# A change to a kernel

A Trainium2 kernel in raw Bass. Each change is traced through the code before it is run; then its result is given, and at the end why.

## The inputs

From the reference program:

~~~python
kernel_name = 'mk_adj_ffn_d2_adj_r2_99be3e'
~~~

The reference program's inputs, by name, type and shape:

~~~text
x: float32 [32, 256, 128]
adj: float32 [256, 256]
L0_gnn_bias_in: float32 [256, 128]
L0_gnn_bias_out: float32 [256, 128]
L0_gnn_gate_w_in: float32 [128, 1]
L0_gnn_gate_b_in: float32 [256, 1]
L0_gnn_gate_w_out: float32 [128, 1]
L0_gnn_gate_b_out: float32 [256, 1]
L0_gnn_loop_gate: float32 [128, 1]
L0_ffn_W1: float32 [128, 512]
L0_ffn_b1: float32 [512]
L0_ffn_Wg: float32 [512, 8]
L0_ffn_bg: float32 [8]
L0_ffn_Wd: float32 [8, 512, 128]
L0_ffn_bd: float32 [8, 128]
L1_gnn_Wg0: float32 [128, 128]
L1_gnn_bg0: float32 [128]
L1_gnn_Wg1: float32 [128, 128]
L1_gnn_bg1: float32 [128]
L1_gnn_Wih: float32 [4, 512, 128]
L1_gnn_Whh: float32 [4, 512, 128]
L1_gnn_bih: float32 [4, 512]
L1_gnn_bhh: float32 [4, 512]
L1_ffn_router_w: float32 [8, 128]
L1_ffn_w1: float32 [8, 341, 128]
L1_ffn_w2: float32 [8, 128, 341]
L1_ffn_w3: float32 [8, 341, 128]
~~~

## The kernel

This version passes the check below. Parts that the changes do not touch are left out, as marked.

~~~python
from contextlib import ExitStack, contextmanager
import concourse.bass as bass
from concourse import mybir
P = 128
F32 = mybir.dt.float32
I32 = mybir.dt.int32
U32 = mybir.dt.uint32
ALU = mybir.AluOpType
ACT = mybir.ActivationFunctionType
AX_X = mybir.AxisListType.X
PE_ENGINE = mybir.EngineType.PE
DVE_ENGINE = mybir.EngineType.DVE
# ... lines 13 to 16 left out
BANK = 512
QUAD = 32
# ... lines 19 to 35 left out
def build(nc, x, adj_t, bias_io, gate_w, gate_b, w1, b1, wg, bg, wd, bd, g0_w, g0_b, g1_w, g1_b, wih_t, whh_t, bih, bhh,
          router_t, up_t, down_t, out):
    TOK, D = x.shape
    NTILE = TOK // P
    N = adj_t.shape[0]
    MC = N // P
# ... lines 42 to 44 left out
    UP = up_t.shape[2] // 2
    KU = -(-UP // P)
    HC = UP // KU
    MAX_SKIP = wih_t.shape[0]
    GATES = 4
    assert D == P and E == 8 and MC == 2 and MAX_SKIP == 4 and HC * KU == UP
    HALVES = 2
    NH = NTILE // HALVES
    NSLOT0 = NTILE + E
    PARTS = ((0, 3 * NH // 4), (3 * NH // 4, 3 * NH // 2), (3 * NH // 2, NTILE))
    KNOWN0 = ((3 * NH // 4 - E + 1) // 4 * 4, (3 * NH // 2 - 2 * (E - 1)) // 4 * 4)
    OPEN0 = KNOWN0[1]
    CLOSED1 = 2 * NTILE
    NS = CLOSED1 + E
    BATCHES = ((0, NH), (NH, NH + NH // 2), (NH + NH // 2, NTILE))
# ... lines 60 to 63 left out
    with ExitStack() as ctx:
        def sb(name, shape, dt=F32):
            return ctx.enter_context(nc.sbuf_tensor("sb_" + name, shape, dt))
        def sem(name):
            return ctx.enter_context(nc.semaphore(name))
# ... lines 69 to 74 left out
        X = sb("X", [P, NTILE, D])
        R1 = sb("R1", [P, NH * DR + NH * D])
        R2 = sb("R2", [P, NTILE * D])
        R3 = sb("R3", [P, 6 * BANK])
        XN = R1[:, 0:NTILE * D].rearrange("p (t d) -> p t d", d=D)
# ... lines 80 to 83 left out
        ident = sb("ident", [P, P])
        before = sb("before", [P, P])
# ... lines 86 to 92 left out
        pair_row = sb("pair_row", [P, NTILE])
# ... lines 94 to 118 left out
        ST = sb("ST", [P, NTILE, 6])
        MEAN = sb("MEAN", [P, NTILE])
        RSTD = sb("RSTD", [P, NTILE])
        ln_t = sb("ln_t", [P, 4, NTILE])
        ln_i = sb("ln_i", [P, NTILE], I32)
        ln_p = sb("ln_p", [P, 4, NTILE // 2])
        ln_pi = sb("ln_pi", [P, NTILE // 2], I32)
        minus_half = sb("minus_half", [P, 8])
        LG = sb("LG", [P, NTILE, E])
        NMR = sb("NMR", [P, NTILE])
        GT = sb("GT", [P, NTILE])
        dest_i = sb("dest_i", [P, 2, NTILE], I32)
        tile_e = sb("tile_e", [P, max(NSLOT0, NS)], I32)
        slot_k = sb("slot_k", [P, NS])
        slot_gate = sb("slot_gate", [P, NS])
        slot_row = sb("slot_row", [P, NS], I32)
        pause_p = sb("pause_p", [P, 1])
        bank = [ctx.enter_context(nc.psum_tensor(f"bank{i}", [P, BANK], F32)) for i in range(8)]
        def view(region, at, *shape):
# ... lines 138 to 141 left out
            v = region[:, at:at + n]
# ... lines 143 to 147 left out
        x_in = [sem(f"x_in{i}") for i in range(NX)]
        wa_in, wb_in, w_in = sem("wa_in"), sem("wb_in"), sem("w_in")
        up_in = sem("up_in")
        const_ready = sem("const_ready")
        zero_ready = sem("zero_ready")
        zeroed = sem("zeroed")
# ... lines 154 to 172 left out
        NA = NTILE // 8
        z_xn, z_xn2, z_tr, z_xt, z_z, z_zb, z_th, z_s, z_us = (
            sem("z_" + n) for n in "normed normed_act transposed copied products zbias tanh gate gate_sum".split())
        a_st, a_ln, a_mixed, a_mul, a_c2, a_c3, a_qs, a_t1, a_x, a_st2 = (
            sem("a_" + n) for n in "stats rstd mixed scaled gated_out gated_loop sum_step summed done stats2".split())
        a_rstd = sem("a_rstd_pool")
        LN_BATCHES = ((0, 1), (1, 2), (2, 5), (5, 8))
        z_xn3 = sem("z_normed_pool")
        LATE = NA // HALVES
        GATE_BATCHES = ((0, 1), (1, 2), (2, 4), (4, 6), (6, 8))
        z_pc, z_lg = sem("z_parts_copied"), sem("z_gates_transposed")
        def batch_of(g, batches):
            return [g < end for first, end in batches].index(True)
        zb, th, sg = (view(R3, 4 * BANK + i * 3 * NTILE, NTILE, 3) for i in range(3))
        us = view(R3, 4 * BANK + 9 * NTILE, NTILE)
# ... lines 188 to 193 left out
        row_sums, bga_ready = sem("row_sums"), sem("bga_ready")
        dve_step = sem("dve_step")
        pool_step = sem("pool_step")
# ... lines 197 to 202 left out
        def route_sems(tag, hidden):
            return RouteSems(*(None if n in ("hidden", "gelu") and not hidden else sem(f"{tag}_{n}") for n in (
# ... lines 205 to 207 left out
        rd_xn_dve = sem("d1_normed_dve")
        b1_part, b1_part_sb, b1_sum = sem("b1_partial"), sem("b1_partial_sb"), sem("b1_summed")
        NG = NTILE // 4
# ... lines 211 to 214 left out
        class RouteSpace:
            def __init__(self, region, at, region2=None, at2=0, nt=NH):
                n = E * nt
                if region2 is None:
                    region2, at2 = region, at + 4 * n
                self.oh = [view(region, at + k * n, E, nt) for k in range(2)]
                self.mask, self.tot = (view(region, at + k * n, E, nt) for k in (2, 3))
                self.cum, self.rank, self.w1, self.w2 = (view(region2, at2 + k * n, E, nt) for k in range(4))
                self.tables = region[:, at:at + 4 * n]
                self.exps = self.oh[1]
        space = {(0, b): RouteSpace(R2, 2 * KH * BANK, nt=hi - lo) for b, (lo, hi) in enumerate(PARTS)}
# ... lines 226 to 241 left out
        s_scat = {l: [sem(f"{'bd'[l]}_scattered{h}") for h in range(3)] for l in range(2)}
        s_gath = [sem(f"b_gathered{i}") for i in range(NX)]
        b2_in = [sem("b2_in0"), sem("b2_in1")]
        b2_tr, b2_xt, b2_h, b2_act, b2_y, b2_yo = (sem("b2_" + n) for n in "tr xt h act y yo".split())
        r2 = HiddenSems(b2_tr, b2_xt, b2_h, b2_act, b2_y)
        b2_out = [sem("b2_out0"), sem("b2_out1")]
        NB2 = NSLOT0 // 4
        B2_READY = (KNOWN0[0] // 4, KNOWN0[1] // 4)
        GATHERS = ((0, 3 * NH // 4, B2_READY[1] + E // 4), (3 * NH // 4, NH, 3 * NH // 8 + E // 4), (NH, NTILE, NB2))
# ... lines 251 to 254 left out
        b3_x, b3_t = sem("b3_x"), sem("b3_t")
        c1_xn, c1_ax, c1_axc, c1_h, c1_hb, c1_hr, c1_z, c1_zc, c1_g, c1_f = (
            sem("g_" + n) for n in "normed mixed mixed_sb h0 h0_biased h0_relu z1 z1_sb h1 done".split())
# ... lines 258 to 263 left out
        l_x, l_g, l_act, l_ig, l_fc, l_c, l_tc, l_h = (sem("l_" + n) for n in "x g act ig fc c tc h".split())
# ... lines 265 to 268 left out
        t_tr, t_x, t_ln, t_rstd = (sem("t_" + n) for n in "transposed added stats rstd".split())
# ... lines 270 to 275 left out
        LG_AT = {i + 1: g for i, g in R_AT.items()}
# ... lines 277 to 279 left out
        ND2 = NS // 8
        D3_GROUPS = (READY[1] + 1, 3 * NH // 8 + 1, ND2)
        D3_ADDS = (17, 15, 13, 11, 9, 7, 5, 3)
        ROWS_ON_ACT = 52
        d2_in = [sem("d2_in0"), sem("d2_in1")]
        d2_tr, d2_xt, d2_h, d2_silu, d2_m, d2_y, d2_yo = (
            sem("d2_" + n) for n in "tr xt h silu m y yo".split())
        d2_w = sem("d2_w")
        d2_meta, d2_meta_step = sem("d2_meta"), sem("d2_meta_step")
        RING = 7
        d2_out = [sem(f"d2_out{i}") for i in range(RING)]
        sl = [view(R3, u * KU * P, KU * P) for u in range(2)]
        hm = [view(R3, (2 + u) * KU * P, KU * P) for u in range(2)]
        first_w = [xn[0][:, :, :].rearrange("p t d -> p (t d)")[:, 0:2 * UP]]
        first_w += [view(R2, j * 8 * D, 2 * UP) for j in range(1, 4)]
        lstm_w = [w[:, :, :].rearrange("p s n -> p (s n)") for w in (wih_sb, whh_sb)]
        later_w = [lstm_w[j // 2][:, j % 2 * 2 * UP:(j % 2 + 1) * 2 * UP] for j in range(4)]
        NW = len(first_w)
        def weights_of(i):
            return first_w[i] if i < NW else later_w[i % NW]
# ... lines 300 to 310 stand in the diff
        lstm_steps = []
        for p, parts in ((1, 8), (2, 4), (3, 4), (4, 2)):
            nw = N // p
            edges = [nw * i // parts for i in range(parts + 1)]
            for i in range(0, parts, 2):
                for t in range(p):
                    for s in range(2):
                        lstm_steps.append((p, t, s, edges[i + s], edges[i + s + 1] - edges[i + s]))
        NL = len(lstm_steps)
        assert all(cw * GH <= BANK for p, t, s, w0, cw in lstm_steps)
        SCATTER_STEP = 13
        def nodes_of(half, p, t, w0, cw):
            first = w0 * p + t
            return F[half][:, first:first + (cw - 1) * p + 1:p, :]
        def gates_of(t):
            return (0, 2, 1, 3) if t > 0 else (0, 2, 3)
        gates_before, sums_before = [0], [0]
# ... lines 328 to 336 left out
        def sweep(eng, first, end, body, ahead=2, more=False, behind=1):
# ... lines 338 to 347 left out
        def run_pairs(eng, first, end, body):
            at = first
            if at % 2:
                body(at, at // 2, 1)
                at += 1
            n = (end - at) // 2
            with eng.Fori(0, n) as h:
                for j in range(2):
                    body(2 * h + (at + j), h + at // 2, j)
            if (end - at) % 2:
# ... lines 358 to 361 left out
        def turns(eng, half, body):
            straight = 1 if half == 0 else 0
            if straight:
                body(0, 0)
            with eng.Fori(0, NGH // 2 - straight) as h:
                h0 = h + straight
                body(2 * h + (2 * straight + half * NGH), h0)
# ... lines 369 to 373 left out
        def _(sp):
            for g in range(NX):
                sp.dma_start(X[:, 8 * g:8 * g + 8, :],
                             x.rearrange("(t p) d -> p t d", p=P)[:, 8 * g:8 * g + 8, :]).then_inc(x_in[g], 16)
                if g == 0:
                    for dst, src in loads_a:
                        sp.dma_start(dst, src).then_inc(wa_in, 16)
            for dst, src in loads_b:
                sp.dma_start(dst, src).then_inc(wb_in, 16)
            for dst, src in loads_w:
                sp.dma_start(dst, src).then_inc(w_in, 16)
            sp.wait_ge(zero_ready, 1)
            sp.wait_ge(w_in, W_ALL)
            for rows in (sorted_in, expert_in):
                zv = rows.rearrange("(p n) d -> p (n d)", p=P)
                n = zv.shape[1]
                for i in range(0, n, ZW):
                    sp.dma_start(zv[:, i:min(i + ZW, n)], zero[:, 0:min(ZW, n - i)]).then_inc(zeroed, 16)
            def rows_of(rows, g, n):
                return rows[bass.ds(g * (n * P), n * P), :].rearrange("(t p) d -> p t d", p=P)
            def b2_store(g, k, u):
                sp.wait_ge(b2_yo, g + 1)
                sp.dma_start(rows_of(sorted_out, g, 4), yb[u]).then_inc(b2_out[u], 16)
            def b2_load(g, u):
                if not known_below(g, 2):
                    sp.wait_ge(b2_tr, g - 1)
                sp.dma_start(xs[u][:, 0:4, :], rows_of(sorted_in, g, 4)).then_inc(b2_in[u], 16)
# ... lines 401 to 403 left out
            sp.wait_ge(s_scat[0][0], 16 * (PARTS[0][1] - PARTS[0][0]))
            sp.wait_ge(a_t1, NA)
            b2_load(0, 0)
            b2_load(1, 1)
            run_pairs(sp, 2, B2_READY[0], b2_both)
            sp.wait_ge(s_scat[0][1], 16 * (PARTS[1][1] - PARTS[1][0]))
            run_pairs(sp, B2_READY[0], B2_READY[1], b2_both)
            sp.wait_ge(s_scat[0][2], 16 * (PARTS[2][1] - PARTS[2][0]))
            run_pairs(sp, B2_READY[1], NB2, b2_both)
            for g in range(NB2 - 2, NB2):
                b2_store(g, g // 2, g % 2)
            sp.wait_ge(b2_y, NB2)
            sp.wait_ge(b2_yo, NB2)
            dv = down_sb.rearrange("p (e k d) -> p e k d", k=KU, d=D)
            for k in range(KU):
                sp.dma_start(dv[0:HC, :, k, :],
                             down_t[:, k * HC:(k + 1) * HC, :].rearrange("e p d -> p e d")).then_inc(up_in, 16)
            sp.wait_ge(l_h, 1)
            for e in range(E):
                sp.dma_start(up_sb[:, e * 2 * UP:(e + 1) * 2 * UP], up_t[e, :, :]).then_inc(up_in, 16)
            def d2_load(g):
                u = g % 2
                if g >= 2:
                    sp.wait_ge(d2_tr, 2 * (g - 1))
                    sp.wait_ge(d2_meta, g - 1)
                sp.dma_start(xe[u], rows_of(expert_in, GROUPS[g], 8)).then_inc(d2_in[u], 16)
            home = expert_out[PADS:PADS + 2 * TOK, :].rearrange("(p t k) d -> p t k d", p=P, k=2)
            def d3_ready(b):
                sp.wait_ge(s_scat[1][1], 16 * NH)
                sp.wait_ge(s_scat[1][2], 16 * NH)
                for i in range(RING):
                    sp.wait_ge(d2_out[i], 128 * len(range(i, D3_GROUPS[b], RING)))
                if b > 0:
                    sp.wait_ge(d3_x, 2 * b * (NF // 2))
            def d3_load(b):
                d3_ready(b)
                for i in D3_OF[b]:
                    d3_block(i)
            def d3_block(i):
                t0, n = D3_BLOCKS[i]
                sp.dma_start(both[i], home[:, t0:t0 + n, :, :]).then_inc(y_in[i], 16)
# ... lines 445 to 451 stand in the diff
            d2_load(0)
            d2_load(1)
            for g in range(2, ND2):
                if g in READY:
                    sp.wait_ge(s_scat[1][1 + READY.index(g)], 16 * NH)
                d2_load(g)
            d3_load(0)
            d3_load(1)
            d3_store(0)
            d3_store(1)
            d3_load(2)
            d3_store(2)
            sp.wait_ge(out_sem, 16 * len(D3_BLOCKS))
        @block.gpsimd
        def _(pool):
            def step(ins):
# ... lines 468 to 471 left out
            step(pool.memset(ident[:, :], 0.0))
            step(pool.affine_select(out=ident[:, :], in_=ident[:, :], compare_op=ALU.not_equal, fill=1.0, base=0,
# ... lines 474 to 483 left out
            pool.iota(pair_row[:, :], [[2, NTILE]], base=PADS, channel_multiplier=2 * NTILE, allow_small_or_imprecise_dtypes=True)
# ... lines 485 to 520 left out
            for g in range(1, NA):
# ... lines 522 to 528 left out
                for t in range(8 * g, 8 * g + 8):
                    ins = pool.tensor_scalar(XN[:, t, :], X[:, t, :], MEAN[:, t:t + 1], RSTD[:, t:t + 1],
# ... lines 531 to 535 left out
            def pause():
                step(pool.memset(pause_p[:, :], 0.0))
# ... lines 538 to 582 left out
            def rows_home(i):
                pool.wait_ge(d2_yo, i + 1)
                pool.indirect_dma_start(
                    out=expert_out, out_offset=bass.IndirectOffsetOnAxis(ap=slot_row[:, i:i + 1], axis=0),
                    in_=yd[i // 8 % RING][:, i % 8, :], in_offset=None).then_inc(d2_out[i // 8 % RING], 16)
# ... lines 588 to 598 left out
                for i in range(2 * (hi - lo)):
                    t, k = lo + i // 2, i % 2
                    pool.wait_ge(d2_h, IN_AT[b - 1] + 5 * i // 8)
                    pool.indirect_dma_start(
                        out=expert_in, out_offset=bass.IndirectOffsetOnAxis(ap=dest_i[:, k, t:t + 1], axis=0),
                        in_=XR[:, t - NH, :], in_offset=None).then_inc(s_scat[1][b], 16)
            for k in range(NGH // 2):
                t_finish(0, k, 2)
            scatter_d()
            for i in range(HOME_FIRST):
                if i in LN_AT:
                    t_finish(1, LN_AT.index(i), NGH // 2)
                rows_home(i)
            rows_in(1)
            for i in range(HOME_FIRST, HOME_MORE):
                rows_home(i)
            rows_in(2)
# ... lines 616 to 621 stand in the diff
                act.wait_ge(r.tr, g + 1)
                act.activation(xt[u][:, 0:BANK], bank[u][:, :], ACT.Copy).then_inc(r.xt, 1)
            act.wait_ge(wa_in, WA_ALL)
            def z_norm(g):
                act.wait_ge(a_ln, batch_of(g, LN_BATCHES) + 1)
                for t in range(8 * g + 4, 8 * g + 8):
                    ins = act.activation(XN[:, t, :], X[:, t, :], ACT.Identity, scale=RSTD[:, t:t + 1], bias=NMR[:, t:t + 1])
                ins.then_inc(z_xn2, 1)
            def z_copy(g):
                if g >= 2:
                    act.wait_ge(z_z, g - 1)
                for h in range(2):
                    act.wait_ge(z_tr, 2 * g + h + 1)
                    act.activation(zt[g % 2][:, h * BANK:(h + 1) * BANK], bank[h][:, :], ACT.Copy).then_inc(z_xt, 1)
            def z_part_copy(i):
                first, end = GATE_BATCHES[i]
# ... lines 638 to 640 left out
                rows = 2 * QUAD * (end - first)
                act.activation(zp[0:rows, :], bank[6][0:rows, :], ACT.Copy).then_inc(z_pc, 1)
# ... lines 643 to 646 left out
            def a_gated(g, first, end):
# ... lines 648 to 651 left out
                for j in range(first, end):
                    t = 8 * g + j % 8
                    if j < 8:
                        ins = act.activation(q2[:, j, :], bias_sb[:, j % MC, 1, :], ACT.Copy, scale=sg[:, t, 1:2])
                    else:
                        ins = act.activation(q3[:, j - 8, :], XN[:, t, :], ACT.Copy, scale=sg[:, t, 2:3])
# ... lines 658 to 681 left out
            def b1_copy(b):
                act.wait_ge(rb.tr, b + 1)
                act.activation(xt[b // 2 % 2][:, b % 2 * BANK:(b % 2 + 1) * BANK], bank[b % 2][:, :], ACT.Copy).then_inc(rb.xt, 1)
# ... lines 685 to 689 left out
            def b1_part_copy(b):
# ... lines 691 to 693 left out
                act.activation(part_sb[b % 2], bank[6][:, :], ACT.Copy).then_inc(b1_part_sb, 1)
            def route_copies(layer, r, b, source):
# ... lines 696 to 698 left out
                act.activation(flat(w.rank), source[:, 0:n], ACT.Copy)
                act.activation(flat(w.tot), source[:, n:2 * n], ACT.Copy).then_inc(r.ranks_sb, 1)
# ... lines 701 to 736 left out
            def hidden_body(r):
                def body(g, k, u, first, last):
# ... lines 739 to 743 left out
                    if not last:
# ... lines 745 to 750 left out
            def r_copy(half, g, source):
# ... lines 752 to 755 left out
                act.activation(r_cols[half][g % 2], source[:, :], ACT.Copy).then_inc(rd.xt, 1)
            def g_mixed(half, i):
# ... lines 758 to 761 left out
                act.activation(axt[i % 2], bank[0][:, :], ACT.Copy).then_inc(c1_axc, 1)
# ... lines 763 to 783 left out
            def load_experts(first):
                _, r = nc.values_load_multi_w_load_instructions(
                    tile_e[0:1, bass.ds(first, 1)], engines=[ACT_ENGINE], min_val=0, max_val=E - 1,
                    skip_runtime_bounds_check_because="clamped to the last expert where it is computed")
                return r[0]
            def take_weights(i, expert):
                act.activation(weights_of(i), up_sb[:, bass.ds(expert * (2 * UP), 2 * UP)], ACT.Copy).then_inc(d2_w, 1)
            def d2_rows(g, h):
# ... lines 792 to 794 left out
                source = bank[h] if g == 0 else bank[0]
                act.activation(xt[g % 2][:, h * BANK:(h + 1) * BANK], source[:, :], ACT.Copy).then_inc(d2_xt, 1)
            funcs = (ACT.Sigmoid, ACT.Sigmoid, ACT.Tanh, ACT.Sigmoid)
            for half in range(HALVES):
                act.wait_ge(b3_x, (half + 1) * NH)
                g_act(half)
                for n, (p, t, s, w0, cw) in enumerate(lstm_steps):
# ... lines 802 to 805 left out
                    for i, k in enumerate(gates_of(t)):
# ... lines 807 to 826 left out
            def rows_out(i):
                act.wait_ge(d2_y, i + 1)
                act.wait_ge(d2_meta, i // 8 + 1)
                act.activation(yd[i // 8][:, i % 8, :], bank[6 + i % 2][:, 0:D], ACT.Copy,
                               scale=slot_gate[:, i:i + 1]).then_inc(d2_yo, 1)
            def r_norm(g):
# ... lines 833 to 835 left out
                for t in range(4 * g, 4 * g + 4):
                    q = NH + t
                    ins = act.activation(XR[:, t, 0:D], X[:, q, :], ACT.Identity, scale=RSTD[:, q:q + 1],
                                         bias=NMR[:, q:q + 1])
                ins.then_inc(rd.xn, 1)
            def r_store(i):
                g = LG_AT[i]
                act.wait_ge(d2_y, i - 1)
                act.activation(LG[:, NH + 4 * g:NH + 4 * g + 4, :],
                               bank[6 + i % 2][:, P:P + 4 * E].rearrange("p (j e) -> p j e", e=E), ACT.Copy).then_inc(rd.st, 1)
            def d2_act(i):
# ... lines 847 to 856 left out
                if i + NW < 8 * ND2:
                    er = load_experts(slot_of(i + NW))
                if i >= 2:
                    act.wait_ge(d2_m, i - 1)
                act.activation(sl[j % 2][0:HC, :], bank[2 + 2 * (j % 2)][0:HC, 0:KU * P], ACT.Silu).then_inc(d2_silu, 1)
                if i + NW < 8 * ND2:
                    take_weights(i + NW, er)
                if j == 2 and g > 0:
                    d2_rows(g, 1)
                if j == 6 and g + 1 < ND2:
                    d2_rows(g + 1, 0)
                if i in LG_AT:
                    r_store(i)
                if 2 <= i < ROWS_ON_ACT + 2:
                    rows_out(i - 2)
                if i in XN_ACT_AT:
                    r_norm(XN_ACT_AT[i])
                for b, at in ROUTE_AT.items():
                    if i == at + 2:
                        route_exp(1, rd, b)
                    if i == at + RANK_COPY_STEP:
# ... lines 878 to 883 stand in the diff
                _, r = nc.values_load_multi_w_load_instructions(
                    tile_e[0:1, bass.ds(first, n)], engines=[PE_ENGINE], min_val=0, max_val=E - 1,
                    skip_runtime_bounds_check_because="clamped to the last expert where it is computed")
                return r
            pe.wait_ge(const_ready, 1)
            pe.wait_ge(wa_in, WA_ALL)
            for m in range(MC):
                mm = pe.matmul(bank[3][:, 0:N], ones[:, :], adj_sb[:, m, :], start=(m == 0), stop=(m == MC - 1))
            mm.then_inc(row_sums, 1)
            def z_transposes(g):
                for h in range(2):
                    if g < LATE:
                        pe.wait_ge((z_xn, z_xn2)[h], g + 1)
                    else:
                        pe.wait_ge(z_xn3, g - LATE + 1)
                    if g > 0:
# ... lines 900 to 902 left out
                    for j in range(4):
                        tr = pe.transpose(bank[h][:, j * P:(j + 1) * P], XN[:, 8 * g + 4 * h + j, :], ident[:, :])
                    tr.then_inc(z_tr, 1)
            def z_products(g):
# ... lines 907 to 911 left out
                for h in range(2):
                    q = 2 * (g - first) + h
                    mm = pe.matmul(bank[6][q * QUAD:(q + 1) * QUAD, :], gw_sb[:, :], zt[g % 2][:, h * BANK:(h + 1) * BANK],
                                   start=True, stop=True, tile_position=(0, q * QUAD))
                mm.then_inc(z_z, 1)
            def z_gates(i):
                first, end = GATE_BATCHES[i]
                rows = 2 * QUAD * (end - first)
# ... lines 920 to 922 left out
                for j in range(4):
                    tr = pe.transpose(bank[7][:, j * P:j * P + rows], zp[0:rows, j * P:(j + 1) * P], ident[0:rows, 0:rows])
                tr.then_inc(z_lg, 1)
            def a_mix(g, nch):
# ... lines 927 to 934 left out
                for m in range(MC):
                    mm = pe.matmul(bank[4 + nch][:, :].rearrange("p (b d) -> p b d", d=D),
                                   adj_sb[:, m, nch * P:(nch + 1) * P], xv[:, :, m, :],
                                   start=(m == 0), stop=(m == MC - 1))
                mm.then_inc(a_mixed, 1)
# ... lines 940 to 954 left out
            def transposes4(g, u, r, rows, ready):
# ... lines 956 to 958 left out
                for j in range(4):
                    tr = pe.transpose(bank[u][:, j * P:(j + 1) * P], rows[u][:, j, :], ident[:, :])
# ... lines 961 to 968 left out
            def rank(layer, r, b, target):
# ... lines 970 to 972 left out
                pe.matmul(target[:, 0:n], before[:, :], m, start=True, stop=True)
                pe.matmul(target[:, n:2 * n], ones[:, :], m, start=True, stop=True).then_inc(r.ranks, 1)
            def b1_transposes(b):
# ... lines 976 to 979 left out
                for j in range(4):
                    tr = pe.transpose(bank[b % 2][:, j * P:(j + 1) * P], XN[:, 4 * b + j, :], ident[:, :])
# ... lines 982 to 990 left out
            def b1_partial(b):
# ... lines 992 to 995 left out
                for c in range(KH):
                    pe.wait_ge(rb.act, KH * b + c + 1)
                    mm = pe.matmul(bank[6][c * QUAD:(c + 1) * QUAD, :], wg_sb[:, c, :], Ht[b % 2][:, c, :],
                                   start=True, stop=True, tile_position=(0, c * QUAD))
                mm.then_inc(b1_part, 1)
            def b1_logits(b):
# ... lines 1002 to 1006 left out
                for j in range(4):
                    tr = pe.transpose(bank[7][:, j * P:(j + 1) * P], part_sb[b % 2][:, j * P:(j + 1) * P], ident[:, :])
# ... lines 1009 to 1065 left out
            def b2_pe(g, k, u, first, last):
# ... lines 1067 to 1069 left out
                if not last:
# ... lines 1071 to 1077 left out
                er = load_experts(4 * g, 4)
                if not known_below(g, 2):
                    pe.wait_ge(b2_yo, g - 1)
                for c in range(KH):
                    pe.wait_ge(b2_act, KH * g + c + 1)
                    for j in range(4):
                        mm = pe.matmul(bank[6 + u][:, j * P:(j + 1) * P], Ht[u][:, c, j * P:(j + 1) * P],
                                       wd_sb[:, c, bass.ds(er[j] * D, D)],
                                       start=(c == 0 and j == 0), stop=(c == KH - 1), skip_group_check=True)
                mm.then_inc(b2_y, 1)
            sweep(pe, 0, NB2, b2_pe, B2_READY[0])
            def t_transposes(half, g, target):
                if g == 0:
                    pe.wait_ge(l_h, (half + 1) * NL)
                for j in range(4):
                    tr = pe.transpose(target[:, j * P:(j + 1) * P],
                                      Fb[half][:, MC * g + j // MC, j % MC * P:(j % MC + 1) * P], ident[:, :])
                tr.then_inc(t_tr, 1)
            def r_transposes(half, g, target):
# ... lines 1097 to 1102 left out
                for j in range(4):
                    tr = pe.transpose(target[:, j * P:(j + 1) * P], XR[:, 4 * g + j, 0:D], ident[:, :])
                tr.then_inc(rd.tr, 1)
            def r_logits(half, g, target, at):
                pe.wait_ge(rd.xt, half * NGH + g + 1)
                for j in range(4):
                    mm = pe.matmul(target[:, at + j * E:at + (j + 1) * E], r_cols[half][g % 2][:, j * P:(j + 1) * P],
                                   rt_sb[:, :], start=True, stop=True)
                mm.then_inc(rd.lg, 1)
            def g_mix(half, i):
# ... lines 1113 to 1116 left out
                for b in range(2):
                    for m in range(MC):
                        mm = pe.matmul(bank[0][:, b * N:(b + 1) * N], xn[i % 2][:, MC * b + m, :], adj_sb[:, m, :],
                                       start=(m == 0), stop=(m == MC - 1))
                mm.then_inc(c1_ax, 1)
# ... lines 1122 to 1127 left out
            def g_second(half, i):
# ... lines 1129 to 1132 left out
                for j in range(4):
                    mm = pe.matmul(bank[2][:, j * P:(j + 1) * P], h1[i % 2][:, j * P:(j + 1) * P], g1_sb[:, :],
                                   start=True, stop=True)
                mm.then_inc(c1_z, 1)
            def g_out(half, i):
# ... lines 1138 to 1141 left out
                for b in range(2):
                    for m in range(MC):
                        mm = pe.matmul(bank[3][:, b * N:(b + 1) * N], zs[i % 2][:, MC * b + m, :], adj_sb[:, m, :],
                                       start=(m == 0), stop=(m == MC - 1))
                mm.then_inc(c1_g, 1)
            for half in range(HALVES):
# ... lines 1148 to 1179 left out
                for n, (p, t, s, w0, cw) in enumerate(lstm_steps):
# ... lines 1181 to 1195 left out
                    for k in gates_of(t):
                        mm = pe.matmul(bank[4 * s + k][:, 0:c].rearrange("p (w b) -> p w b", b=GH),
                                       wih_sb[:, p - 1, k * P:(k + 1) * P], xin, start=True, stop=(t == 0))
                        if t == 0:
                            mm.then_inc(l_g, 1)
# ... lines 1201 to 1205 left out
            def d2_transposes(g, h):
                pe.wait_ge(d2_in[g % 2], 16 * (g // 2 + 1))
                if g > 0:
                    pe.wait_ge(d2_xt, 2 * g + h)
                target = bank[h] if g == 0 else bank[0]
                for j in range(4):
                    tr = pe.transpose(target[:, j * P:(j + 1) * P], xe[g % 2][:, 4 * h + j, 0:D], ident[:, :])
                tr.then_inc(d2_tr, 1)
            def d2_up(i, j, u, g, straight):
                pe.wait_ge(d2_xt, 2 * g + j // 4 + 1)
                pe.wait_ge(d2_w, i + 1)
                if not straight:
                    pe.wait_ge(d2_m, i - 1)
                for part in range(2):
                    for c in range(KU):
                        mm = pe.matmul(bank[2 + 2 * (j % 2) + part][0:HC, c * P:(c + 1) * P],
# ... lines 1222 to 1233 stand in the diff
            def d2_pe(i):
                g, j = i // 8, i % 8
                if i - 2 == 8 * READY[0]:
                    pe.wait_ge(rd.tiles, 2)
                if i - 2 == 8 * (READY[1] + 1):
                    pe.wait_ge(rd.tiles, 3)
                if i >= 2:
                    er = load_experts(slot_of(i - 2), 1)
                if i in R_AT:
                    r = R_AT[i]
                    if r == 0:
                        pe.wait_ge(t_x, 2 * NGH)
                    else:
                        pe.wait_ge(rd.xt, NGH + r)
                    r_transposes(1, r, bank[1])
                if i == 1:
# ... lines 1250 to 1258 left out
                for b, at in ROUTE_AT.items():
                    if i == at + RANK_STEP:
                        pe.wait_ge(d2_xt, 2 * g + 2)
                        rank(1, rd, b, bank[0])
                    if i == at + RANK_STEP + 2:
                        pe.wait_ge(rd.ranks_sb, b + 1)
                if j == 6 and g + 1 < ND2:
                    d2_transposes(g + 1, 0)
                if i in LG_AT:
                    pe.wait_ge(d2_yo, i - 3)
                    r_logits(1, LG_AT[i], bank[6 + j % 2], P)
                if i >= 2:
                    d2_down(i - 2, j, er[0], i < 4)
            pe.wait_ge(l_act, gates_before[NL] + gates_before[NL - 1])
            d2_transposes(0, 0)
            d2_transposes(0, 1)
            pe.wait_ge(rd.tiles, 1)
            pe.wait_ge(up_in, 16 * (KU + E))
# ... lines 1277 to 1284 stand in the diff
                link(dve, ins)
            def ln_finish(lo, hi):
                me, ve, mo, vo = (ST[:, lo:hi, i] for i in (1, 2, 4, 5))
                s, d, v, t = (ln_t[:, i, 0:hi - lo] for i in range(4))
                dve.tensor_tensor(s, me, mo, ALU.add)
                dve.tensor_tensor(d, me, mo, ALU.subtract)
                L(dve.tensor_tensor(v, ve, vo, ALU.add))
                dve.tensor_scalar(MEAN[:, lo:hi], s, 0.5, None, ALU.mult)
                dve.tensor_scalar(v, v, 1.0 / D, LN_EPS, ALU.mult, ALU.add)
                L(dve.tensor_tensor(d, d, d, ALU.mult))
                L(dve.scalar_tensor_tensor(v, d, 0.25, v, ALU.mult, ALU.add))
                guess = ln_i[:, 0:hi - lo]
                L(dve.tensor_scalar(guess, v.bitcast(I32), -0.5, float(RSQRT_MAGIC), ALU.mult, ALU.add))
                y = guess.bitcast(F32)
                for i in range(3):
                    L(dve.tensor_tensor(t, y, y, ALU.mult))
                    L(dve.scalar_tensor_tensor(t, t, -0.5, v, ALU.mult, ALU.mult))
                    L(dve.scalar_tensor_tensor(RSTD[:, lo:hi], t, 1.5, y, ALU.add, ALU.mult))
                    y = RSTD[:, lo:hi]
            def z_stats(g):
                dve.wait_ge(x_in[g], 16)
                for t in range(8 * g, 8 * g + 8):
                    ins = dve.bn_stats(ST[:, t, :], X[:, t, :])
                ins.then_inc(a_st, 1)
            def norm_tiles(first, end, done):
                for t in range(first, end):
                    ins = dve.tensor_scalar(XN[:, t, :], X[:, t, :], MEAN[:, t:t + 1], RSTD[:, t:t + 1], ALU.subtract, ALU.mult)
# ... lines 1312 to 1346 left out
            def a_finish(g):
# ... lines 1348 to 1351 left out
                xv = X[:, 8 * g:8 * g + 8, :]
                dve.scalar_tensor_tensor(xv, t1, 0.0, xv, ALU.max, ALU.add).then_inc(a_x, 1)
                dve.wait_ge(a_x, g + 1)
                for t in range(8 * g, 8 * g + 8):
                    ins = dve.bn_stats(ST[:, t, :], X[:, t, :])
# ... lines 1357 to 1364 left out
            def b1_store(b):
                dve.wait_ge(rb.lg, b + 1)
                rows = LG[:, 4 * b:4 * b + 4, :]
                dve.tensor_reduce(rows, bank[7][:, :].rearrange("p (j c q) -> p j q c", c=KH, q=QUAD)[:, :, 0:E, :],
                                  AX_X, ALU.add).then_inc(b1_sum, 1)
                dve.wait_ge(b1_sum, b + 1)
                dve.tensor_tensor(rows, rows, bcast(bg_sb[:, :], 1, 4), ALU.add).then_inc(rb.st, 1)
# ... lines 1372 to 1404 left out
            def t_add(half, g, source):
                n = half * NGH + g
                xv = X[:, 4 * n:4 * n + 4, :]
                dve.wait_ge(t_tr, n + 1)
                dve.tensor_tensor(xv, source[:, :].rearrange("p (a b) -> p a b", b=P), xv, ALU.add).then_inc(t_x, 1)
            def t_stats(half, g):
                n = half * NGH + g
                dve.wait_ge(t_x, n + 1)
                for t in range(4 * n, 4 * n + 4):
                    ins = dve.bn_stats(ST[:, t, :], X[:, t, :])
                ins.then_inc(t_ln, 1)
            def r_norm(half, g, done):
# ... lines 1417 to 1421 left out
                for t in range(4 * g, 4 * g + 4):
                    q = half * NH + t
                    ins = dve.tensor_scalar(XR[:, t, 0:D], X[:, q, :], MEAN[:, q:q + 1], RSTD[:, q:q + 1],
                                            ALU.subtract, ALU.mult)
                ins.then_inc(done, 1)
            def r_store(half, g, n, source):
                dve.wait_ge(rd.lg, half * NGH + g + n)
                t = half * NH + 4 * g
                dve.tensor_copy(LG[:, t:t + 4 * n, :],
                                source[:, 0:4 * n * E].rearrange("p (j e) -> p j e", e=E)).then_inc(rd.st, n)
            class Places:
# ... lines 1433 to 1497 left out
                def rows(self, k):
# ... lines 1499 to 1504 left out
            class OpenPlaces(Places):
# ... lines 1506 to 1509 left out
                def counts(self, part):
# ... lines 1511 to 1551 left out
                    elif b == 1:
# ... lines 1553 to 1561 left out
                        if skip:
                            rows = float(P * skip[1])
                            L(dve.tensor_scalar(turn, low, -1.0, float(P * skip[0]), ALU.mult, ALU.add))
                            L(dve.tensor_tensor(base, turn, edge, ALU.is_ge))
                            L(dve.scalar_tensor_tensor(turn, base, float(2 * NTILE * P), turn, ALU.mult, ALU.add))
                            L(dve.scalar_tensor_tensor(high, base, rows, high, ALU.mult, ALU.add))
                            L(dve.tensor_scalar(high, high, -rows, None, ALU.add))
# ... lines 1569 to 1611 left out
                def table_rest(self):
                    b, te, (m0, m1, m2) = self.b, self.te, self.most
                    first, known = self.known[b]
                    if b == 0:
                        dve.memset(te[:, m0:m1], float(E))
                        L(dve.memset(te[:, m1:m2], 2.0 * E))
                        at = self.table_of(m2)
                        L(dve.tensor_copy(tile_e[:, at:at + E], iota_s[:, 0:E]))
                    rows = slice(first, known)
                    for _ in range((0, 1, 3)[b]):
                        more = slot_k[:, rows]
                        L(dve.tensor_scalar(more, te[:, rows], float(E), -float(E), ALU.is_ge, ALU.mult))
                        L(dve.tensor_tensor(te[:, rows], te[:, rows], more, ALU.add))
                    if b == 2:
                        L(dve.tensor_scalar(te[:, rows], te[:, rows], float(E - 1), None, ALU.min))
                    at = self.table_of(first)
                    dve.tensor_copy(tile_e[:, at:at + known - first], te[:, rows]).then_inc(self.r.tiles, 1)
                    dve.wait_ge(self.r.tiles, b + 1)
            def table_b(slot):
                return OPEN0 if slot == NTILE else slot + E if slot >= OPEN0 else slot
# ... lines 1632 to 1634 left out
            in_b = [OpenPlaces(0, b, rb, 1, tiles, tiles[1] // 4, open_row_b[:, :], te[:, 0:NTILE], table_b,
                               (PARTS[0][1], PARTS[1][1], NTILE),
                               ((0, KNOWN0[0]), (KNOWN0[0], KNOWN0[1]), (KNOWN0[1], NTILE)), (OPEN0, E))
                    for b, tiles in enumerate(PARTS)]
            in_d = [OpenPlaces(1, b, rd, 2, tiles, tiles[1] // 4, open_row[:, :], te1, table_d,
                               (2 * NH, 3 * NH, CLOSED1),
                               ((0, 8 * READY[0]), (8 * READY[0], 8 * READY[1]), (8 * READY[1], CLOSED1)), None)
                    for b, tiles in enumerate(BATCHES)]
            for p in range(NA):
# ... lines 1644 to 1661 left out
                if p == NA - 1:
                    in_b[1].places()
                    in_b[1].rows(0)
# ... lines 1665 to 1671 left out
                if p - 1 in CHOICE_TURNS and CHOICE_TURNS[p - 1] == 0:
# ... lines 1673 to 1675 left out
                    in_b[0].rows(0)
# ... lines 1677 to 1686 left out
            def b3_tile(t):
                if t % 8 == 0:
                    dve.wait_ge(s_gath[t // 8], 16 * 8)
                dve.scalar_tensor_tensor(X[:, t, :], XN[:, t, :], GT[:, t:t + 1], X[:, t, :], ALU.mult,
                                         ALU.add).then_inc(b3_x, 1)
                if t % 2 == 1:
                    dve.wait_ge(b3_x, t + 1)
                    for q in (t - 1, t):
                        dve.bn_stats(ST[:, q, :], X[:, q, :]).then_inc(b3_t, 1)
# ... lines 1696 to 1698 left out
            def g_norm(half, i):
# ... lines 1700 to 1702 left out
                for j in range(4):
                    q = 4 * n + j
                    ins = dve.tensor_scalar(xn[i % 2][:, j, :], X[:, q, :], MEAN[:, q:q + 1], RSTD[:, q:q + 1],
                                            ALU.subtract, ALU.mult)
                ins.then_inc(c1_xn, 1)
            def b2_dve(g, k, u, first, last):
# ... lines 1709 to 1711 left out
                _, er = nc.values_load_multi_w_load_instructions(
                    tile_e[0:1, bass.ds(4 * g, 4)], engines=[DVE_ENGINE], min_val=0, max_val=E - 1,
                    skip_runtime_bounds_check_because="clamped to the last expert where it is computed")
# ... lines 1715 to 1717 left out
                for j in range(4):
                    ins = dve.tensor_tensor(yb[u][:, j, :], bank[6 + u][:, j * P:(j + 1) * P],
                                            bd_sb[:, bass.ds(er[j] * D, D)], ALU.add)
# ... lines 1721 to 1730 left out
            in_b[2].rows(0)
# ... lines 1732 to 1775 left out
            def d_route(n):
# ... lines 1777 to 1796 left out
                elif n == 11:
                    p.rows(0)
# ... lines 1799 to 1801 left out
                elif n == 13:
                    p.weights(2)
                    p.rows(1)
# ... lines 1805 to 1807 left out
            for half in range(HALVES):
# ... lines 1809 to 1828 left out
                        r_store(0, i - 4, 2, bank[7])
                for u in range(2):
                    dve.wait_ge(b2_out[u], 16 * (NB2 // 2))
                l_cell(half, 0)
                for n in range(NL):
                    if half == 0 and n >= NL - 2:
                        g_norm(1, n - (NL - 2))
                    l_out(half, n)
                    if n + 1 < NL and lstm_steps[n + 1][1] == 0:
                        l_cell(half, n + 1)
                    if half > 0:
                        d_route(n)
                    if n + 1 < NL and lstm_steps[n + 1][1] > 0:
                        l_cell(half, n + 1)
                    if half == 0 and n < NH:
                        b3_tile(NH + n)
                    if half == 0 and n == NL - 3:
# ... lines 1846 to 1855 stand in the diff
                cols = slice(8 * g, 8 * g + 8)
                row = xe[u]
                if part == 0:
                    dve.wait_ge(d2_in[u], 16 * (g // 2 + 1))
                    dve.tensor_tensor(slot_k[:, cols], row[:, :, D + 2],
                                      te1[:, at:at + 8],
                                      ALU.not_equal).then_inc(d2_meta_step, 1)
                elif part == 1:
                    dve.wait_ge(d2_meta_step, 2 * g + 1)
                    dve.tensor_tensor(slot_gate[:, cols], row[:, :, D + 1], slot_k[:, cols], ALU.mult)
                    dve.tensor_tensor(slot_k[:, cols], row[:, :, D + 3], slot_k[:, cols], ALU.add).then_inc(d2_meta_step, 1)
                elif part == 2:
                    dve.wait_ge(d2_meta_step, 2 * g + 2)
                    dve.tensor_tensor(slot_gate[:, cols], slot_gate[:, cols], row[:, :, D], ALU.add)
                    dve.tensor_tensor(slot_row[:, cols], slot_k[:, cols], pad_row[:, cols], ALU.max).then_inc(d2_meta, 1)
            def d3_add(i, k):
                t0, n = D3_BLOCKS[i]
                xv = X[:, t0:t0 + n, :]
                if k == 0:
                    dve.wait_ge(y_in[i], 16)
                else:
                    dve.wait_ge(d3_x, 2 * i + 1)
                dve.tensor_tensor(xv, both[i][:, :, k, :], xv, ALU.add).then_inc(d3_x, 1)
            def d2_route(p, step):
# ... lines 1880 to 1897 left out
                elif step in (10, 11):
                    p.rows(step - 10)
# ... lines 1900 to 1911 left out
            for g in range(ND2):
                dve.wait_ge(d2_meta, g + 1)
                for j in range(8):
# ... lines 1915 to 1918 left out
                    dve.tensor_tensor(hm[j % 2][0:HC, :], sl[j % 2][0:HC, :], bank[3 + 2 * (j % 2)][0:HC, 0:KU * P],
                                      ALU.mult).then_inc(d2_m, 1)
                    if i in T_AT:
                        t_add(1, T_AT[i], bank[1])
                    if i == ROWS_ON_ACT + 2:
                        dve.wait_ge(d2_yo, ROWS_ON_ACT)
                    if i >= ROWS_ON_ACT + 2:
                        d2_rows_out(i - 2)
                    if i in T_AT:
                        t_stats(1, T_AT[i])
                    if i in XN_DVE_AT:
                        r_norm(1, XN_DVE_AT[i], rd_xn_dve)
                    for b, at in ROUTE_AT.items():
                        if at <= i < at + 15:
                            d2_route(in_d[b], i - at)
                    if 4 <= j < 7 and g + 1 < ND2:
                        d2_slots(g + 1, j - 4)
                    if 8 * ND2 - i in D3_ADDS:
                        n = D3_ADDS.index(8 * ND2 - i)
# ... lines 1938 to 1946 stand in the diff
    N = i["adj"].shape[0]
    E, H, C = i["L1_ffn_w1"].shape
    S, G4, Dh = i["L1_gnn_Wih"].shape
    x = c(i["x"].reshape(-1, i["x"].shape[-1]))
    pad = -H % (-(-H // 128))
    up1, up3 = (np.pad(np.transpose(i[n], (0, 2, 1)), ((0, 0), (0, 0), (0, pad))) for n in ("L1_ffn_w1", "L1_ffn_w3"))
    return dict(
        x=x, adj_t=c(i["adj"].T),
        bias_io=c(np.concatenate([i["L0_gnn_bias_in"], i["L0_gnn_bias_out"]], axis=1)),
        gate_w=c(np.concatenate([i["L0_gnn_gate_w_in"], i["L0_gnn_gate_w_out"], i["L0_gnn_loop_gate"]], axis=1)),
        gate_b=c(np.concatenate([i["L0_gnn_gate_b_in"], i["L0_gnn_gate_b_out"],
                                 np.zeros((N, 1), i["L0_gnn_gate_b_in"].dtype)], axis=1)),
        w1=c(i["L0_ffn_W1"]), b1=c(i["L0_ffn_b1"].reshape(-1, 128).T), wg=c(i["L0_ffn_Wg"]), bg=c(i["L0_ffn_bg"]),
        wd=c(np.transpose(i["L0_ffn_Wd"], (1, 0, 2)).reshape(i["L0_ffn_Wd"].shape[1], -1)),
        bd=c(i["L0_ffn_bd"].reshape(-1)),
        g0_w=c(i["L1_gnn_Wg0"]), g0_b=c(i["L1_gnn_bg0"].reshape(-1, 1)), g1_w=c(i["L1_gnn_Wg1"]), g1_b=c(i["L1_gnn_bg1"]),
# ... lines 1963 to 1968 left out
def kernel(**inputs):
# ... lines 1970 to 1973 left out
    arrays = layouts({name: np.asarray(a) for name, a in inputs.items()})
    nc = bacc.Bacc("TRN2", target_bir_lowering=False, num_devices=1)
    aps = [nc.dram_tensor(name, a.shape, mybir.dt.from_np(a.dtype), kind="ExternalInput").ap()
           for name, a in arrays.items()]
# ... lines 1978 to 1981 left out
~~~

## The check

Each version is built for the chip and then run in the instruction-level simulator with its race detector on. The run must end, and the outputs must be finite and agree with the reference within bounds. A version can fail by a data race, a semaphore race, a deadlock, NaN or inf, wrong values, a read of memory that it has not written, or a refusal by the build. The simulator fills memory that was never written with NaN and refuses most reads of bytes that still belong to an earlier tile.

## Change 1, to the kernel above

~~~diff
--- before.py
+++ after.py
@@ -300,11 +300,15 @@
         xe = [view(XS, u * 8 * DR, 8, DR) for u in range(2)]
         yd = [view(R2, i * 8 * D, 8, D) for i in range(RING)]
         NF = NH // 8
-        D3_BLOCKS = [(8 * i, 8) for i in range(NF + NF // 2)] + [(t, 4) for t in range(NH + NH // 2, NTILE, 4)]
+        LATEST = NH + NH // 2
+        D3_BLOCKS = [(8 * i, 8) for i in range(NF + NF // 2)]
+        D3_BLOCKS += [(LATEST, 4), (LATEST + 4, 4), (LATEST + 8, 2), (LATEST + 10, 2), (LATEST + 12, 4)]
+        D3_ON_PE = {len(D3_BLOCKS) - 2: 2, len(D3_BLOCKS) - 1: 4}
         D3_OF = (range(NF), range(NF, NF + NF // 2), range(NF + NF // 2, len(D3_BLOCKS)))
         both = [view(R1, t0 % NH * 2 * D, n, 2, D) for t0, n in D3_BLOCKS]
         y_in = [sem(f"y_in{i}") for i in range(len(D3_BLOCKS))]
-        d3_x = sem("d3_x")
+        d3_x, d3_sum, d3_sum_out = sem("d3_x"), sem("d3_sum"), sem("d3_sum_out")
+        rows_sent = sem("rows_sent")
         out_sem = sem("out_sem")
         GH = NH // MC
         Fb = [f.rearrange("p n b -> p b n") for f in F]
@@ -445,7 +449,10 @@
             def d3_store(b):
                 for i in D3_OF[b]:
                     t0, n = D3_BLOCKS[i]
-                    sp.wait_ge(d3_x, 2 * i + 2)
+                    if i in D3_ON_PE:
+                        sp.wait_ge(d3_sum_out, 1 + i - min(D3_ON_PE))
+                    else:
+                        sp.wait_ge(d3_x, 2 * i + 2)
                     sp.dma_start(out.rearrange("(t p) d -> p t d", p=P)[:, t0:t0 + n, :],
                                  X[:, t0:t0 + n, :]).then_inc(out_sem, 16)
             sp.wait_ge(s_scat[1][0], 32 * NH)
@@ -616,6 +623,7 @@
             for i in range(HOME_MORE, 8 * ND2):
                 pool.wait_ge(d2_h, min(HOME_REST + 5 * (i - HOME_MORE) // 8, 8 * ND2))
                 rows_home(i)
+            pool.memset(pause_p[:, :], 0.0).then_inc(rows_sent, 1)
         @block.scalar
         def _(act):
             def copy_xt(r, g, u):
@@ -878,6 +886,11 @@
                         route_copies(1, rd, b, bank[0])
             for i in range(8 * ND2):
                 d2_act(i)
+            for i, at in D3_ON_PE.items():
+                t0, n = D3_BLOCKS[i]
+                act.wait_ge(d3_sum, 1 + i - min(D3_ON_PE))
+                act.activation(X[:, t0:t0 + n, :], bank[at][:, 0:n * D].rearrange("p (n d) -> p n d", d=D),
+                               ACT.Copy).then_inc(d3_sum_out, 1)
         @block.tensor
         def _(pe):
             def load_experts(first, n):
@@ -1222,12 +1235,13 @@
                                        weights_of(i)[:, part * UP + c * HC:part * UP + (c + 1) * HC],
                                        xt[u][:, j * P:(j + 1) * P], start=True, stop=True)
                 mm.then_inc(d2_h, 1)
-            def d2_down(i, j, expert, straight):
+            def d2_down(i, j, expert, straight, target=None):
+                target = target or bank[6 + j % 2]
                 pe.wait_ge(d2_m, i + 1)
                 if not straight:
                     pe.wait_ge(d2_yo, i - 1)
                 for c in range(KU):
-                    mm = pe.matmul(bank[6 + j % 2][:, 0:D], hm[j % 2][0:HC, c * P:(c + 1) * P],
+                    mm = pe.matmul(target[:, 0:D], hm[j % 2][0:HC, c * P:(c + 1) * P],
                                    down_sb[0:HC, bass.ds(expert * (KU * D) + c * D, D)],
                                    start=(c == 0), stop=(c == KU - 1))
                 mm.then_inc(d2_y, 1)
@@ -1277,8 +1291,19 @@
             for i in range(8 * ND2):
                 d2_pe(i)
             er = load_experts(slot_of(8 * ND2 - 2), 2)
-            for j in (6, 7):
-                d2_down(8 * (ND2 - 1) + j, j, er[j - 6], False)
+            d2_down(8 * ND2 - 2, 6, er[0], False)
+            d2_down(8 * ND2 - 1, 7, er[1], True, bank[0])
+            def d3_term(i, rows, first, last):
+                t0, n = D3_BLOCKS[i]
+                return pe.matmul(bank[D3_ON_PE[i]][:, 0:n * D].rearrange("p (n d) -> p n d", d=D), ident[:, :], rows,
+                                 start=first, stop=last)
+            for i, (t0, n) in enumerate(D3_BLOCKS):
+                if i in D3_ON_PE:
+                    d3_term(i, X[:, t0:t0 + n, :], True, False)
+            for i in D3_ON_PE:
+                pe.wait_ge(y_in[i], 16)
+                d3_term(i, both[i][:, :, 0, :], False, False)
+                d3_term(i, both[i][:, :, 1, :], False, True).then_inc(d3_sum, 1)
         @block.vector
         def _(dve):
             def L(ins):
@@ -1846,10 +1871,11 @@
                         b3_finish(1)
             def d2_rows_out(i):
                 g, j = i // 8, i % 8
+                source = bank[0] if i == 8 * ND2 - 1 else bank[6 + j % 2]
                 dve.wait_ge(d2_y, i + 1)
                 if j == 0 and g >= RING:
                     dve.wait_ge(d2_out[g % RING], 128 * (g // RING))
-                dve.tensor_scalar(yd[g % RING][:, j, :], bank[6 + j % 2][:, 0:D], slot_gate[:, i:i + 1], None,
+                dve.tensor_scalar(yd[g % RING][:, j, :], source[:, 0:D], slot_gate[:, i:i + 1], None,
                                   ALU.mult).then_inc(d2_yo, 1)
             def d2_slots(g, part):
                 u, at = g % 2, slot_of(8 * g)
@@ -1938,9 +1964,11 @@
                         d3_add(n // 2, n % 2)
             for i in (8 * ND2 - 2, 8 * ND2 - 1):
                 d2_rows_out(i)
+            dve.wait_ge(rows_sent, 1)
             for i in [*D3_OF[1], *D3_OF[2]]:
-                for k in range(2):
-                    d3_add(i, k)
+                if i not in D3_ON_PE:
+                    for k in range(2):
+                        d3_add(i, k)
 def layouts(i):
     import numpy as np
     c = np.ascontiguousarray
~~~

### Trace

1. The diff in order.
 - Setup: `D3_BLOCKS` gets a tail of sizes 4, 4, 2, 2, 4. `D3_ON_PE` maps the last two blocks to banks 2 and 4. New semaphores are `d3_sum`, `d3_sum_out` and `rows_sent`; `y_in` changes length.
 - SP: `d3_store` waits on `d3_sum_out` for the two PE blocks.
 - Pool: a final `memset` of `pause_p` increments `rows_sent`.
 - ACT: copies banks 2 and 4 into `X` after `d3_sum`.
 - PE: `d2_down` gets `target`; the last one goes to bank 0 with `straight=True`; `d3_term` matmuls follow.
 - DVE: `d2_rows_out` reads bank 0 for the last slot, then waits on `rows_sent` and skips the PE blocks.

2. Sizes. `LN_BATCHES` ends at 8 and is indexed by g below `NA = NTILE // 8`, which suggests NTILE = 64, NH = 32, NF = 4. The eight `D3_ADDS` give blocks 0..3, which fits NF = 4. LATEST = 48. Blocks 0..5 are 8 tiles each (0..47), then (48,4), (52,4), (56,2), (58,2), (60,4), which ends at 64. Coverage is exact, with 11 blocks. `D3_ON_PE` = {9: 2, 10: 4}. `D3_OF` = 0..3, 4..5, 6..10.

3. Do the `d3_x` thresholds still hold? DVE adds blocks 0..3 in the loop (8 increments), then 4..8, reaching 18. `d3_add(i, 1)` waits for `2 * i + 1`; at i = 8 that is 17, the value after its k = 0 add. The stores wait for 2i+2, and block 8 needs 18. Only the trailing indices are skipped, so no threshold passes 18. `out_sem` is waited for at 16*11, and the three `d3_store` calls issue 11 stores. The counts agree.

4. Is the `both` space free when blocks 9 and 10 are loaded? Block 9 starts at 58 % 32 * 256 = 6656, block 10 at 28 * 256 = 7168; both lie in block 3's old space (tiles 24..31). `d3_ready(2)` waits `d3_x >= 2 * 2 * 2` = 8, which follows the last add of block 3. The rows in `home` are complete because it also waits for `d2_out[i]` over all 17 groups. Both conditions precede the load, and PE waits `y_in[i]` 16, the full count, before reading.

5. Last `d2_down`. ND2 = 136 / 8 = 17, so i = 134 goes to bank 6 with the `d2_yo` wait for 133, and i = 135 goes to bank 0 with no `d2_yo` wait. Who last used bank 0? PE transposes of group 16 (both halves, `target = ... bank[0]`), read by ACT in `d2_rows`. `d2_up` for j = 7 waits `d2_xt >= 2 * 16 + 2` = 34, which covers both copies and comes earlier on PE. The rank results in bank 0 are read by `route_copies`, and PE waits `rd.ranks_sb` two steps later. The r and t transposes visible use bank 1. So bank 0 is idle, and dropping the `d2_yo` wait loses nothing, since that wait guarded bank 7.

6. The reader: `source = bank[0] if i == 8 * ND2 - 1`. ROWS_ON_ACT = 52, so slots 134 and 135 are both read by DVE after the loop, behind `d2_y >= i + 1`. PE raises `d2_y` to 136 on the bank 0 matmul's last chunk. The writer and reader name the same bank. `target or bank[...]` meets None on every other call; for bank 0 it tests the truth of a handle, and no printed line gives that handle a false value.

7. Banks 2 and 4: can `d3_term` hit a live read? `d2_up` for i = 134 (j = 6) wrote banks 2 and 3, for i = 135 banks 4 and 5. ACT's Silu reads 2 and 4 into `sl`; DVE multiplies `sl` with banks 3 and 5 and increments `d2_m`. Before `d3_term`, `d2_down(135)` waits `d2_m >= 136`. DVE's wait on `d2_silu` lies in the left-out lines 1915 to 1918. The product needs `sl`, and the unchanged `d2_up`, which rewrites bank 2 after only `d2_m >= i - 1`, rests on the same chain. So the new writes are behind both Silu reads.

8. Accumulation. PE order: X into bank 2 (start), X into bank 4 (start), then for block 9 wait, +k0, +k1 (stop); block 10 likewise. The Trainium skill's PSUM page says a start clears bits over its whole bank; the two open groups are in different banks, so neither clears the other's. Nothing else writes bank 2 or 4 in between. Widths are 2*128 = 256 and 4*128 = 512 columns, within one bank. `ident.T @ rows` is the rows unchanged, in fp32; `a_mix` already uses 512-column fp32 matmuls with a 3-D output. `both[i][:, :, 0, :]` has dim 0 as partition and a step of 256 elements within the row. Legal.

9. Are `X` tiles 58..63 final when PE reads them? The last writer before is `t_add(1, ...)` on DVE. PE waits `t_x >= 2 * NGH` before `r_transposes` with r = 0, and NGH = 8 groups per half gives exactly 16 adds in all. `R_AT` is in left-out lines, but r = 0 must be present, since rows of group 0 of that half need logits. So all adds precede the read.

10. ACT's write of `X`: does any earlier reader remain? PE's own reads finish before the `d3_sum` increment, since matmuls complete in program order. DVE's `t_stats` and `r_norm` come on DVE ahead of the `d2_m` increment to 136 on which PE's chain rests. ACT's own `r_norm` comes on ACT ahead of its last Silu, which DVE waits for before that same `d2_m` increment, so ACT's wait on `d3_sum` covers it. The other DVE adds touch tiles up to 57. ACT reads bank 2 while PE may write bank 4: different banks. DVE's late reads are banks 6 and 0. No collision.

11. ACT and SP values: block 9 gives `d3_sum` 1 and `d3_sum_out` 1, block 10 gives 2 and 2. `min(D3_ON_PE)` is 9, so the waits are 1 and 2. One incrementer each.

12. Does `rows_sent` close a cycle? Pool reaches the memset after `rows_home(135)`, which needs `d2_yo` 136 and `d2_h` at most 136. DVE issues `d2_rows_out(134)` and `(135)` before its wait, and PE's two downs need only `d2_m`, `d2_yo` 133 and experts. SP sits in `d3_store(1)` waiting for `d3_x` 12; that comes after `rows_sent`, which needs nothing from SP at that point beyond the group loads already issued. Then `d3_load(2)` feeds `y_in[6..10]`, PE, ACT and the stores. The chain is linear. `pause_p` is only written, by Pool, and earlier writes went through `step`.

13. Semaphores rise by three new names plus one `y_in` (10 to 11). The total cannot be formed with left-out lines, but the visible names leave a wide margin below 256.

14. Weighing: no fault was found. The riskiest new access is PE's overwrite of banks 2 and 4 after ACT's Silu, closed by `pe.wait_ge(d2_m, i + 1)` at i = 135; next is bank 0, closed by `pe.wait_ge(d2_xt, 2 * g + j // 4 + 1)`. Remaining doubt lies in unseen lines. The forecast is a pass.

Verdict before the run: it passes the check (chance of passing: 88 in 100).

### Result

The version passed the check. It also gave the right result on a Trainium2 chip.

## Why change 1 passed

A near version failed with a semaphore race:

~~~text
SemaphoreRace: DVE (I-18203) waits for semaphore $232 d2_out2 >= 368, which can be met by Pool (I-2609) (incremented it to 272), Pool (I-2614) (incremented it to 288), Pool (I-2619) (incremented it to 304), Pool (I-2624) (incremented it to 320), Pool (I-2629) (incremented it to 336), Pool (I-2634) (incremented it to 352), Pool (I-2639) (incremented it to 368) and also by Pool (I-2614) (incremented it to 288), Pool (I-2619) (incremented it to 304), Pool (I-2624) (incremented it to 320), Pool (I-2629) (incremented it to 336), Pool (I-2634) (incremented it to 352), Pool (I-2639) (incremented it to 368), Pool (I-2644) (incremented it to 384): on hardware the wait may pass after either.
~~~

From that version to this one:

~~~diff
--- before.py
+++ after.py
@@ -309,4 +309,5 @@
         y_in = [sem(f"y_in{i}") for i in range(len(D3_BLOCKS))]
         d3_x, d3_sum, d3_sum_out = sem("d3_x"), sem("d3_sum"), sem("d3_sum_out")
+        rows_sent = sem("rows_sent")
         out_sem = sem("out_sem")
         GH = NH // MC
@@ -623,4 +624,5 @@
                 pool.wait_ge(d2_h, min(HOME_REST + 5 * (i - HOME_MORE) // 8, 8 * ND2))
                 rows_home(i)
+            pool.memset(pause_p[:, :], 0.0).then_inc(rows_sent, 1)
         @block.scalar
         def _(act):
@@ -1963,5 +1965,5 @@
             for i in (8 * ND2 - 2, 8 * ND2 - 1):
                 d2_rows_out(i)
-            dve.wait_ge(d2_out[(ND2 - 1) % RING], 128 * ((ND2 - 1) // RING) + 16 * 7)
+            dve.wait_ge(rows_sent, 1)
             for i in [*D3_OF[1], *D3_OF[2]]:
                 if i not in D3_ON_PE:
~~~

The easiest break was the hold that DVE takes before its last adds. Here it is `dve.wait_ge(rows_sent, 1)`, and only Pool's closing `memset` increments `rows_sent`, once. A single increment can meet the wait.

The near version waited on `d2_out[(ND2 - 1) % RING]` for `128 * ((ND2 - 1) // RING) + 16 * 7`. With `ND2` 17 and `RING` 7 that is `d2_out2 >= 368`. Groups 2 and 9 give 256, and the eight row DMAs of group 16 give 16 each, up to 384. The message lists two sets of seven: one ends with I-2639, the other omits I-2609 and ends with I-2644. The wait names no particular seven.

The rule comes from the message; the DMA page supports it, since DMAs finish independently and an intermediate count does not tell which have landed.

`rows_sent` does not show that the DMAs landed, and the adds do not need that: `d3_ready(2)` waits for all of 384 before loading blocks 6 to 10 into `both`, blocks 4 and 5 are loaded behind `d3_ready(1)`, which waits for the first 13 groups, and `d3_add` waits for `y_in`. What the hold gains is not shown by anything printed.

The trace in hindsight. Step 12 treated this hold, with step 4: the `rows_sent` chain is linear and the last loads wait for full `d2_out` counts. Step 12 tested only for a cycle; it did not state that `rows_sent` has one incrementer.

Step 13 is likely false: "the visible names leave a wide margin below 256". The message numbers `d2_out2` as $232. If numbering follows declaration, four more `d2_out`, 11 `y_in`, `d3_x`, `d3_sum`, `d3_sum_out`, `rows_sent` and `out_sem` reach about 252. They fitted.

Steps 7, 9 and 10 rest on left-out lines (the `d2_silu` wait, `R_AT`, `T_AT`); the pass settles them for the simulator, and the right result on the chip agrees.

To carry over. When a wait is placed on a semaphore that several DMAs in flight raise, check that its value is their full total, or that each increment it leaves out is ordered after the wait or after the increments it counts; otherwise a partial count can be met by different sets, while a dedicated semaphore with one increment cannot.
